# A change to a kernel

A Trainium2 kernel in Tile for eight cores. Each change is traced through the code before it is run; then its result is given, and at the end why.

## The inputs

From the reference program:

~~~python
kernel_name = 'mk_early_fusion_d1_tok_img2048_r4_8fb439'
~~~

The reference program's inputs, by name, type and shape, before any split over the cores:

~~~text
x: bfloat16 [8, 256, 64, 2]
txt: bfloat16 [8, 77, 512]
L0_tok_log_dt: bfloat16 [256]
L0_tok_B_ri: bfloat16 [256, 64, 2]
L0_tok_inv_A_real: bfloat16 [256, 64]
L0_tok_A_imag: bfloat16 [256, 64]
L0_attn_w_qkv: bfloat16 [512, 1536]
L0_attn_w_out: bfloat16 [512, 512]
L0_attn_decay_param: bfloat16 [16]
L0_ffn_w1: bfloat16 [2048, 512]
L0_ffn_b1: bfloat16 [2048]
L0_ffn_gamma: bfloat16 [2048]
L0_ffn_beta: bfloat16 [2048]
L0_ffn_w2: bfloat16 [512, 2048]
L0_ffn_b2: bfloat16 [512]
~~~

## The kernel

This version passes the check below. Parts that the changes do not touch are left out, as marked.

~~~python
from concourse import mybir
from concourse.masks import make_identity
ALL = ("core_a", "core_b", "hbm")
F32 = mybir.dt.float32
BF = mybir.dt.bfloat16
H16 = mybir.dt.float16
ACT = mybir.ActivationFunctionType
OP = mybir.AluOpType
AX = mybir.AxisListType
ENG = mybir.EngineType
GROUPS = [list(range(8))]
LN2 = 0.6931471805599453
TILES = ((0, 128), (128, 128), (256, 77))
# ... lines 14 to 17 left out
        "L0_tok_log_dt": (ALL,),
        "L0_tok_B_ri": (ALL, None, None),
        "L0_tok_inv_A_real": (ALL, None),
        "L0_tok_A_imag": (ALL, None),
        "L0_ffn_w1": (ALL, None),
        "L0_ffn_w2": (None, ALL),
    }
def bc(ap, axis, n):
    v = ap.unsqueeze(axis)
    shape = list(v.shape)
    shape[axis] = n
    return v.broadcast_to(shape)
def kernel(tc, ins, outs):
    nc = tc.nc
    with tc.manual_schedule(engines={ENG.PE, ENG.Activation, ENG.DVE, ENG.SP}):
        body(tc, nc, ins, outs[0])
def body(tc, nc, ins, out):
    V, S, P, T = nc.vector, nc.scalar, nc.gpsimd, nc.tensor
    sb_cm = tc.sbuf_pool(name="sb", bufs=1)
    sb = sb_cm.__enter__()
    ps_cm = tc.psum_pool(name="ps", bufs=2)
    ps = ps_cm.__enter__()
    def bank(tag, shape, dt=F32, name="b"):
        return ps.tile(shape, dt, name=name, tag=tag, bufs=1 if tag in "oj" else 2)
    fp_cm = tc.sbuf_pool(name="fp", bufs=1)
    fp = fp_cm.__enter__()
    s1_cm = tc.sbuf_pool(name="s1", bufs=1)
    s1 = s1_cm.__enter__()
    pA = s1.tile([16, 2, 64], BF, name="pA")
    pL = s1.tile([16, 2], BF, name="pL")
    pI = s1.tile([16, 2, 64], BF, name="pI")
    pB = s1.tile([16, 2, 64, 2], BF, name="pB")
    xin = s1.tile([128, 2, 64, 2], BF, name="xin")
    S.dma_start(out=pL[:], in_=ins["L0_tok_log_dt"].rearrange("(h g) -> h g", g=2))
    nc.sync.dma_start(out=pA[:], in_=ins["L0_tok_inv_A_real"].rearrange("(h g) n -> h g n", g=2))
    S.dma_start(out=pI[:], in_=ins["L0_tok_A_imag"].rearrange("(h g) n -> h g n", g=2))
# ... lines 54 to 60 stand in the diff
    nc.sync.dma_start(out=txn[:], in_=ins["txt"].rearrange("b t d -> (b t) d"))
    decr = s1.tile([1, 16], BF, name="decr")
    nc.sync.dma_start(out=decr[:], in_=ins["L0_attn_decay_param"][:].unsqueeze(0))
    wq = sb.tile([128, 4, 1536], BF, name="wq")
    def load_wq(i):
        return nc.sync.dma_start(out=wq[:, i, :], in_=ins["L0_attn_w_qkv"][128 * i:128 * (i + 1), :])
    load_wq(0)
    load_wq(1)
    b1r = sb.tile([128, 2048], BF, name="b1r")
    b2b = sb.tile([128, 512], BF, name="b2b")
    gam = sb.tile([128, 2048], BF, name="gam")
    bet = sb.tile([128, 2048], BF, name="bet")
    wo = sb.tile([128, 4, 512], BF, name="wo")
    S.preload_act_table_set("natural_log_exp_and_others")
    idb = sb.tile([128, 128], BF, name="idb")
    make_identity(nc, idb[:])
    nln2 = s1.tile([128, 1], F32, name="nln2")
    P.memset(nln2[:], -LN2)
    Z = s1.tile([128, 2, 8, 2, 16], F32, name="Z")
    P.memset(Z[:, 0, 0], 1.0)
    P.memset(Z[:, 1, 0], 0.0)
    onesF = s1.tile([128, 128], F32, name="onesF")
    P.memset(onesF[:], 1.0)
    epst = sb.tile([128, 1], F32, name="epst")
    P.memset(epst[:], 1e-5)
    r1536 = sb.tile([128, 1], F32, name="r1536")
    P.memset(r1536[:], 1536.0)
    mhalf = sb.tile([128, 1], F32, name="mhalf")
# ... lines 89 to 102 stand in the diff
    V.memset(W[64:128, :, 0].rearrange("p r c i h -> p r (c i h)"), 0.0)
    def warm(k):
        jb = bank("j", [128, 512], name="jb")
        for _ in range(k):
            T.matmul(jb[:], idb[:], wq[:, 0, 0:512], start=True, stop=True)
    pLb = s1.tile([16, 2, 64], BF, name="pLb")
    V.tensor_copy(pLb[:], bc(pL[:], 2, 64))
    fA, fL, fI = (t_[:].rearrange("h g n -> h (g n)") for t_ in (pA, pLb, pI))
    fB = pB[:].rearrange("h g n r -> h (g n) r")
    i16 = idb[0:16, 0:16]
    pp1 = bank("a", [128, 2, 16], name="pp1")
    T.matmul(pp1[:, 0], fL, i16, start=True, stop=True)
    T.matmul(pp1[:, 1], fA, i16, start=True, stop=False)
    T.matmul(pp1[:, 1], fL, i16, start=False, stop=True)
    ed = s1.tile([128, 2, 16], F32, name="ed")
    S.activation(ed[:, 1], pp1[:, 1], ACT.Exp, bias=nln2[:])
    S.activation(ed[:, 0], pp1[:, 0], ACT.Exp)
    pp2 = bank("t", [128, 3, 16], BF, name="pp2")
    T.transpose(pp2[:, 0], fI, i16)
    T.transpose(pp2[:, 1], fB[:, :, 0], i16)
    T.transpose(pp2[:, 2], fB[:, :, 1], i16)
    xp = bank("a", [128, 2, 128], BF, name="xp")
    xv = xin[:].rearrange("p g n r -> p (g n) r")
    for r in range(2):
        T.transpose(xp[:, r, :], xv[:, :, r], idb[:])
    ab = s1.tile([128, 2, 16], F32, name="ab")
    S.copy(ab[:], pp2[:, 1:3])
    C = s1.tile([128, 2, 8, 16], F32, name="C")
    S.copy(C[:].rearrange("p r c h -> p (r c h)"), xp[:].rearrange("p r f -> p (r f)"))
    dt = ed[:, 0]
    uz = s1.tile([128, 2, 16], F32, name="uz")
    V.tensor_scalar(uz[:, 0], ed[:, 1], 1.0, None, op0=OP.add, op1=OP.bypass)
    V.scalar_tensor_tensor(uz[:, 1], pp2[:, 0], 0.5, dt, op0=OP.mult, op1=OP.mult)
    sq = s1.tile([128, 2, 16], F32, name="sq")
    V.tensor_tensor(sq[:], uz[:], uz[:], op=OP.mult)
    den = s1.tile([128, 16], F32, name="den")
    V.tensor_tensor(den[:], sq[:, 0], sq[:, 1], op=OP.add)
    V.reciprocal(den[:], den[:])
    t2 = s1.tile([128, 2, 16], F32, name="t2")
    V.scalar_tensor_tensor(t2[:], uz[:], 2.0, bc(den[:], 1, 2), op0=OP.mult, op1=OP.mult)
    V.tensor_scalar(Z[:, 0, 1, 0], t2[:, 0], -1.0, None, op0=OP.add, op1=OP.bypass)
    V.tensor_scalar(Z[:, 1, 1, 0], t2[:, 1], -1.0, None, op0=OP.mult, op1=OP.bypass)
    nsq = [0]
    def csq(o, a):
        nsq[0] += 1
        p0 = s1.tile([128, 2, 16], F32, name=f"sq{nsq[0]}")
        V.tensor_tensor(p0[:], a, a, op=OP.mult)
        V.scalar_tensor_tensor(o[:, 1], a[:, 0], 2.0, a[:, 1], op0=OP.mult, op1=OP.mult)
        V.tensor_tensor(o[:, 0], p0[:, 0], p0[:, 1], op=OP.subtract)
    def cmul(eng, o, a, b, n, m, tag, cj=False):
        p0 = s1.tile([128, 2, n, m], F32, name=f"p0{tag}")
        p1 = s1.tile([128, 2, n, m], F32, name=f"p1{tag}")
        eng.tensor_tensor(p0[:], a, bc(bc(b[:, 0], 1, n), 1, 2), op=OP.mult)
        eng.tensor_tensor(p1[:], a, bc(bc(b[:, 1], 1, n), 1, 2), op=OP.mult)
        o0, o1 = (OP.add, OP.subtract) if cj else (OP.subtract, OP.add)
        eng.tensor_tensor(o[:, 0], p0[:, 0], p1[:, 1], op=o0)
        return eng.tensor_tensor(o[:, 1], p0[:, 1], p1[:, 0], op=o1)
    td = s1.tile([128, 2, 16], F32, name="td")
    P.tensor_tensor(td[:], t2[:], bc(dt, 1, 2), op=OP.mult)
    G = s1.tile([128, 2, 1, 16], F32, name="G")
    cmul(P, G[:], td[:].unsqueeze(2), ab[:], 1, 16, "g")
    Cp = s1.tile([128, 2, 8, 16], BF, name="Cp")
    cp_i = cmul(P, Cp[:], C[:], G[:, :, 0, :], 8, 16, "c")
    asum = s1.tile([128, 2], F32, name="asum")
    junk = s1.tile([128, 1024], BF, name="junk")
    S.activation(junk[:], w1n[:].rearrange("p a d -> p (a d)"), ACT.Abs, accum_out=asum[:, 0:1])
    S.activation(junk[:], w2n[:].rearrange("p a d -> p (a d)"), ACT.Abs, accum_out=asum[:, 1:2])
    psum2 = bank("t", [128, 2], name="psum2")
    T.matmul(psum2[:], onesF[:], asum[:], start=True, stop=True)
    csum = s1.tile([128, 2], F32, name="csum")
    csum_i = S.copy(csum[:], psum2[:])
    tT = sb.tile([128, 4, 77], BF, name="tT")
    ptx = bank("t", [128, 4, 78], BF, name="ptx")
    for i in range(4):
        T.transpose(ptx[:, i, 0:77], txn[:, 128 * i:128 * i + 128], idb[0:77, 0:77])
# ... lines 178 to 193 stand in the diff
            (recv,) = cc.sems
            inc = cc.remote_dma_broadcast_einops(call[:], csum[:], remote_sem=recv, repeat="R p f -> S p R f")
            cc.wait_inc(recv, inc, acquire=[call[:]])
            call_send = cc.last_trigger
    for k in (1, 2):
        csq(Z[:, :, 2 * k, 0], Z[:, :, k, 0])
    csq(Z[:, :, 1, 1], Z[:, :, 4, 0])
    for k in (1, 2):
        csq(Z[:, :, 2 * k, 1], Z[:, :, k, 1])
    PP = s1.tile([128, 2, 8, 16], F32, name="PP")
# ... lines 204 to 215 stand in the diff
    ld = load_wq(2)
    tc.add_manual_dep(ld.ins, pa_i.ins.name,
                      mybir.DependencyInfo(mybir.DependencyClass.Sync, mybir.DependencyReason.DATA),
                      reason="the small gather goes first")
    load_wq(3)
    nc.sync.dma_start(out=wo[:], in_=ins["L0_attn_w_out"].rearrange("(a p) d -> p a d", p=128))
    nc.sync.dma_start(out=b1r[0:2, :], in_=ins["L0_ffn_b1"][:].unsqueeze(0).broadcast_to([2, 2048]))
    nc.sync.dma_start(out=b2b[:], in_=ins["L0_ffn_b2"][:].unsqueeze(0).broadcast_to([128, 512]))
    nc.sync.dma_start(out=gam[:], in_=ins["L0_ffn_gamma"][:].unsqueeze(0).broadcast_to([128, 2048]))
    nc.sync.dma_start(out=bet[:], in_=ins["L0_ffn_beta"][:].unsqueeze(0).broadcast_to([128, 2048]))
    cmul(P, PP[:, :, 3:5], PP[:, :, 1:3], PP[:, :, 2], 2, 16, "pb")
    cmul(P, P16[:, :, 5:8], PP[:, :, 1:4], PP[:, :, 4], 3, 16, "pc")
    for g in range(2):
# ... lines 229 to 238 stand in the diff
        V.tensor_tensor(vp[:, j], bc(Z16[:, ra, :, 1], 2, 8), bc(Z16[:, rb, :, 0], 1, 8), op=OP.mult)
    fl = "p a b h -> p (a b h)"
    for r, o_ in ((0, OP.subtract), (1, OP.add)):
        V.tensor_tensor(V16[:, r, 0].rearrange("p j h -> p (j h)"), vp[:, 2 * r].rearrange(fl),
                        vp[:, 2 * r + 1].rearrange(fl), op=o_)
        S.copy(V16[:, r, 1].rearrange("p j h -> p (j h)"), V16[:, r, 0].rearrange("p j h -> p (j h)"))
    thr = sb.tile([128, 2, 2], F32, name="thr")
    V.tensor_scalar(thr[:, 0], mraw[:], 1e-5, 0.5, op0=OP.max, op1=OP.mult)
    V.tensor_scalar(thr[:, 1], mraw[:], 1e-5, -0.5, op0=OP.max, op1=OP.mult)
    mw = sb.tile([128, 2], F32, name="mw")
    Vw = V16[:].rearrange("p r d j h -> p r (d j) h")
    asrc = sb.tile([128, 8, 4, 16, 2], BF, name="asrc")
    def wgroup(eng, h0, h1):
        hs, nh = slice(h0, h1), h1 - h0
        pr = s1.tile([128, 4, 8, 7, nh], BF, name=f"pr{h0}")
        for j, (ra, rb) in enumerate(((0, 0), (1, 1), (1, 0), (0, 1))):
            eng.tensor_tensor(pr[:, j], bc(Cp[:, ra, :, hs], 2, 7), bc(P16[:, rb, 1:8, hs], 1, 8), op=OP.mult)
        for g in range(2):
            gs = slice(64 * g, 64 * g + 64)
            eng.tensor_tensor(W[gs, 0, g, :, 1:8, hs], pr[gs, 0], pr[gs, 1], op=OP.add)
            eng.tensor_tensor(W[gs, 1, g, :, 1:8, hs], pr[gs, 2], pr[gs, 3], op=OP.subtract)
    kp = [bank("ffot"[b], [128, 4, 2, 8, 8], name=f"kp{b}") for b in range(4)]
    def wmm(b):
        for h in range(4):
            for r in range(2):
                T.matmul(kp[b][:, h].rearrange("p g c i -> p (g c i)"), Vw[:, r, :, 4 * b + h],
                         W[:, r, :, :, :, 4 * b + h].rearrange("p g c i -> p (g c i)"),
                         start=(r == 0), stop=(r == 1))
    def evac(b, par):
        gs = slice(64 * par, 64 * par + 64)
        src = kp[b][gs, :, :, :, par::2].rearrange("p h g c i -> p (h g) c i")
        return asrc[gs, :, :, 4 * b:4 * b + 4, :].rearrange("p c i h g -> p (h g) c i"), src
    wgroup(P, 12, 16)
    wgroup(V, 0, 8)
    wgroup(V, 8, 12)
    st2 = bank("a", [128, 2, 128], name="st2")
    for i in range(4):
# ... lines 276 to 288 stand in the diff
                off = 512 * a + 128 * kd
            else:
                off = 256 * c_ + 128 * hb_
            for u in range(2):
                T.matmul(wp[:, 128 * c_:128 * c_ + 128], sgs[j][u][:, off:off + 128], idb[:],
                         start=(u == 0), stop=(u == 1))
        return wp
    lnst = {}
    def stats_act(t, st):
        n = TILES[t][1]
        mb = fp.tile([128, n], BF, name="mb", tag="mb", bufs=2)
        S.copy(mb[:], st[:, 0, 0:n])
        ms = fp.tile([128, n], F32, name="ms", tag="ms", bufs=2)
        S.activation(ms[:], st[:, 0, 0:n], ACT.Square)
        lnst[t] = (mb, ms, st)
    def hview(t):
        return tT[:] if t == 2 else kTv[:, :, 4 * t:4 * t + 4, :]
    def like(t, ap):
        return ap if t == 2 else ap.rearrange("p i (r h) -> p i r h", r=4)
    def ln_xm(t):
        n = TILES[t][1]
        mb = lnst[t][0]
        xm = fp.tile([128, 4, n], BF, name="xm", tag="xm", bufs=2)
        mv = mb[:] if t == 2 else mb[:].rearrange("p (r h) -> p r h", r=4)
        V.tensor_tensor(like(t, xm[:]), hview(t), bc(mv, 1, 4), op=OP.subtract)
        return xm
    def ln_var(t):
        n = TILES[t][1]
        _, ms, st = lnst[t]
        va = fp.tile([128, n], F32, name="va", tag="va", bufs=2)
        V.tensor_tensor(va[:], st[:, 1, 0:n], ms[:], op=OP.subtract)
        V.tensor_scalar(va[:], va[:], 0.0, None, op0=OP.max, op1=OP.bypass)
        S.activation(va[:], va[:], ACT.Ln, bias=epst[:])
        rs = fp.tile([128, n], BF, name="rs", tag="rs", bufs=2)
        S.activation(rs[:], va[:], ACT.Exp, scale=-0.5)
        return rs
    def ln_xn(t, xm, rs):
        n = TILES[t][1]
        xn = fp.tile([128, 4, n], BF, name="xn", tag="xn", bufs=3)
# ... lines 328 to 338 stand in the diff
    wmm(3)
    wmm(2)
    for b in range(2):
        for par in range(2):
            S.copy(*evac(b, par))
    xm2 = ln_xm(2)
    rs2_ = ln_var(2)
    V.tensor_copy(*evac(3, 0))
    S.copy(*evac(3, 1))
    V.tensor_copy(*evac(2, 0))
    S.copy(*evac(2, 1))
    xn2 = ln_xn(2, xm2, rs2_)
    warm(3)
    kT = sb.tile([128, 8, 128], BF, name="kT")
    with tc.collective(replica_groups=GROUPS, shared_outs=[kT[:]], sems=1, stream="k") as cc:
        (recv,) = cc.sems
        inc = cc.remote_dma_broadcast_einops(kT[:], asrc[:].rearrange("p c i h g -> p c (i h g)"),
                                             remote_sem=recv, rearrange="R P S F -> S P R F")
        cc.wait_inc(recv, inc, acquire=[kT[:]])
        kT_send = cc.last_trigger
    kTv = kT[:].rearrange("p r (i h) -> p i r h", i=4)
    wall = []
    def wsend(j):
        al = sb.tile([128, 8, 1024], BF, name=f"wall{j}")
        with tc.issue_after(kT_send.ins):
            with tc.collective(replica_groups=GROUPS, shared_outs=[al[:]], sems=1, stream=f"w{j}") as cc:
                (recv,) = cc.sems
                inc = cc.remote_dma_broadcast_einops(al[:], wts[j][:].rearrange("p a b -> p (a b)"), remote_sem=recv,
                                                     repeat="R p f -> S p R f")
                cc.wait_inc(recv, inc, acquire=[al[:]])
        wall.append(al)
    class St:
        pass
    tl = [St() for _ in TILES]
    for t, s in enumerate(tl):
# ... lines 374 to 389 stand in the diff
        sqt = fp.tile([128, 4, s.n], BF, name="sqt", tag="sqt", bufs=2)
# ... lines 391 to 459 stand in the diff
        s.ph = bank("a", [s.n, 512], name="ph")
        for i in range(4):
            T.matmul(s.ph[:, 128 * i:128 * i + 128],
                     tT[:, i, :] if s.t == 2 else hK[:, i, 4 * s.t:4 * s.t + 4, :].rearrange("p r h -> p (r h)"),
                     idb[:], start=(i == 0), stop=False, skip_group_check=True)
    def k_ph(s):
        for m in range(4):
            T.matmul(s.ph[:], s.at[:, m, :], wo[:, m, :], start=False, stop=(m == 3), skip_group_check=True)
    def k_bn(s):
        n = s.n
        st = small(n, "st", w=6)
        V.bn_stats(st[:], s.ph[:])
        s.mv = small(n, "mv", w=2)
        V.bn_aggr(s.mv[:], st[:])
        s.rsl = small(n, "rsl")
        P.tensor_scalar(s.rsl[:], s.mv[:, 1:2], 1e-5, 1.0, op0=OP.add, op1=OP.mult)
        P.tensor_tensor(s.rsl[:], s.rsl[:], mhalf[0:n, :], op=OP.pow)
        nm_ = small(n, "nm")
        V.tensor_scalar(nm_[:], s.mv[:, 0:1], -1.0, None, op0=OP.mult, op1=OP.bypass)
        s.cn = f2.tile([n, 512], F32, name="cn", tag="cn", bufs=2)
        S.activation(s.cn[:], s.ph[:], ACT.Identity, bias=nm_[:])
        s.hb = f2.tile([n, 512], F32, name="hb", tag="hb", bufs=3)
        P.tensor_scalar(s.hb[:], s.cn[:], s.mv[:, 0:1], 1.0, op0=OP.add, op1=OP.mult)
        P.tensor_tensor(s.hb[:], s.hb[:], b2b[0:n, :], op=OP.add)
    def k_am(s):
        n = s.n
        am = small(n, "am")
        V.tensor_reduce(am[:], s.cn[:], axis=AX.X, op=OP.max, apply_absolute_value=True)
        m2 = small(n, "m2a")
        V.tensor_scalar(m2[:], am[:], s.rsl[:], 1e-5, op0=OP.mult, op1=OP.max)
        rc = small(n, "rca")
        V.reciprocal(rc[:], m2[:])
        qs = small(n, "qsa")
        V.tensor_scalar(qs[:], rc[:], s.rsl[:], 127.0, op0=OP.mult, op1=OP.mult)
# ... lines 494 to 502 stand in the diff
    def k_xq(s):
        n = s.n
        pt = bank("t", [128, 4, 128], H16, name="pt")
        for i in range(4):
            T.transpose(pt[:, i, 0:n], s.q1[:, 128 * i:128 * i + 128], idh[0:n, 0:n])
        pb = bank("t", [128, 128], BF, name="pb")
        T.transpose(pb[:, 0:n], s.hl[:], idb[0:n, 0:n])
        s.xq = f2.tile([128, 4, n], BF, name="xq", tag="xq", bufs=2)
        V.tensor_scalar(s.xq[:], pt[:, :, 0:n], -1536.0, None, op0=OP.add, op1=OP.bypass)
        s.hlT = f2.tile([128, n], BF, name="hlT", tag="hlT", bufs=2)
        V.tensor_copy(s.hlT[:], pb[:, 0:n])
        s.g = f2.tile([n, 2048], H16, name="g", tag="g", bufs=2)
        s.sa = small(n, "sa", w=4)
        s.s2 = small(n, "s2", w=4)
    def k_f1(s, f):
        pf = bank("f", [s.n, 512], name="pf")
        for i in range(4):
            T.matmul(pf[:].rearrange("p (r f) -> p r f", r=2), s.xq[:, i, :], w1all[:, 2 * f:2 * f + 2, i, :],
                     start=(i == 0), stop=False)
        T.matmul(pf[:], s.hlT[:], b1r[:, 512 * f:512 * f + 512], start=False, stop=True)
        S.activation(s.g[:, 512 * f:512 * f + 512], pf[:], ACT.Gelu, scale=s.dq1[:], accum_out=s.sa[:, f:f + 1])
    def k_sq(s, f):
        jk = f2.tile([s.n, 512], H16, name="jk", tag="jk", bufs=2)
        S.activation(jk[:], s.g[:, 512 * f:512 * f + 512], ACT.Square, accum_out=s.s2[:, f:f + 1])
    def k_ms(s):
        n = s.n
        s.mu = small(n, "mu")
        mm = small(n, "mm")
        vr = small(n, "vr")
        s4 = small(n, "s4")
        V.tensor_reduce(s.mu[:], s.sa[:], axis=AX.X, op=OP.add)
        V.tensor_reduce(s4[:], s.s2[:], axis=AX.X, op=OP.add)
        V.tensor_scalar(s.mu[:], s.mu[:], 1.0 / 2048.0, None, op0=OP.mult, op1=OP.bypass)
        V.tensor_tensor(mm[:], s.mu[:], s.mu[:], op=OP.mult)
        V.scalar_tensor_tensor(vr[:], s4[:], 1.0 / 2048.0, mm[:], op0=OP.mult, op1=OP.subtract)
        s.rs2 = small(n, "rs2")
        P.tensor_scalar(s.rs2[:], vr[:], 0.0, 1e-5, op0=OP.max, op1=OP.add)
        P.tensor_tensor(s.rs2[:], s.rs2[:], mhalf[0:n, :], op=OP.pow)
    def k_y(s):
        n, PC = s.n, (1408, 1408, 1664)[s.t]
        y = s.y = f2.tile([n, 2048], H16, name="y", tag="y", bufs=2)
        V.tensor_scalar(y[:, PC:], s.g[:, PC:], s.mu[:], s.rs2[:], op0=OP.subtract, op1=OP.mult)
        P.tensor_tensor(y[:, PC:], y[:, PC:], gam[0:n, PC:], op=OP.mult)
        P.tensor_tensor(y[:, PC:], y[:, PC:], bet[0:n, PC:], op=OP.add)
        V.tensor_scalar(y[:, 0:PC], s.g[:, 0:PC], s.mu[:], s.rs2[:], op0=OP.subtract, op1=OP.mult)
        V.tensor_tensor(y[:, 0:PC], y[:, 0:PC], gam[0:n, 0:PC], op=OP.mult)
        V.tensor_tensor(y[:, 0:PC], y[:, 0:PC], bet[0:n, 0:PC], op=OP.add)
    def k_am2(s):
        n = s.n
        am = small(n, "am2")
        V.tensor_reduce(am[:], s.y[:], axis=AX.X, op=OP.max, apply_absolute_value=True)
        m2 = small(n, "m2b")
        V.tensor_scalar(m2[:], am[:], 1e-5, None, op0=OP.max, op1=OP.bypass)
        rc = small(n, "rcb")
        V.reciprocal(rc[:], m2[:])
# ... lines 558 to 564 stand in the diff
        c0 = 1024 * hf
        if s.t == 2:
            V.tensor_scalar(s.q2[:, c0:c0 + 1024], s.y[:, c0:c0 + 1024], s.qs2[:], 1536.0, op0=OP.mult, op1=OP.add)
        else:
            S.activation(s.q2[:, c0:c0 + 1024], s.y[:, c0:c0 + 1024], ACT.Identity, bias=r1536[0:s.n, :],
                         scale=s.qs2[:])
    def k_pg(s, hf):
        n = s.n
        pg = bank("t", [128, 8, 128], H16, name="pg")
        for i in range(8):
            c0 = 128 * (8 * hf + i)
            T.transpose(pg[:, i, 0:n], s.q2[:, c0:c0 + 128], idh[0:n, 0:n])
        V.tensor_scalar(s.gq[:, 8 * hf:8 * hf + 8, :], pg[:, :, 0:n], -1536.0, None, op0=OP.add, op1=OP.bypass)
    def k_po(s, hf):
        if hf == 0:
            s.po = bank("o", [s.n, 512], name="po")
        for i in range(8 * hf, 8 * hf + 8):
            T.matmul(s.po[:], s.gq[:, i, :], w2all[:, i, :], start=(i == 0), stop=(i == 15))
    def k_out(s):
        t, t0, n = s.t, s.t0, s.n
        ot = f2.tile([n, 512], BF, name="ot", tag="ot", bufs=2)
        V.scalar_tensor_tensor(ot[:], s.po[:], s.dq2[:], s.hb[:], op0=OP.mult, op1=OP.add)
        og = f2.tile([n, 8, 512], BF, name="og", tag="og", bufs=3)
        with tc.collective(replica_groups=GROUPS, shared_outs=[og[:]], sems=1, stream=f"o{t}") as cc:
            (recv,) = cc.sems
            inc = cc.remote_dma_broadcast_einops(og[:], ot[:], remote_sem=recv, repeat="R p f -> S p R f")
# ... lines 591 to 613 stand in the diff
    V.tensor_scalar(mw[:], mraw[:], 1e-5, None, op0=OP.max, op1=OP.bypass)
    imw = sb.tile([128, 2], F32, name="imw")
    V.reciprocal(imw[:], mw[:])
    s1_cm.__exit__(None, None, None)
    f2_cm = tc.sbuf_pool(name="f2", bufs=1, reuse_waits="tile")
    f2 = f2_cm.__enter__()
    hls = []
    for n in (128, 128, 77):
# ... lines 622 to 691 stand in the diff
    k_f1(B, 2)
    k_sq(B, 1)
    k_f1(B, 3)
    k_sq(B, 2)
    k_sq(B, 3)
    k_f1(X, 0)
    k_ms(B)
    k_am2(A)
    k_f1(X, 1)
    k_sq(X, 0)
    k_q2(A, 0)
    k_f1(X, 2)
    k_q2(A, 1)
    k_sq(X, 1)
    k_f1(X, 3)
    k_sq(X, 2)
    k_sq(X, 3)
    k_y(B)
    warm(2)
    k_pg(A, 0)
    k_pg(A, 1)
    k_ms(X)
    k_po(A, 0)
    k_po(A, 1)
    k_am2(B)
    k_q2(B, 0)
    k_q2(B, 1)
    k_y(X)
    k_out(A)
    warm(6)
    k_pg(B, 0)
    k_pg(B, 1)
    k_po(B, 0)
    k_po(B, 1)
    k_am2(X)
    warm(6)
    k_q2(X, 0)
    k_pg(X, 0)
    k_q2(X, 1)
    warm(2)
    k_pg(X, 1)
    k_po(X, 0)
    k_po(X, 1)
    k_out(B)
    k_out(X)
# ... lines 737 to 740 left out
~~~

## The check

Each version is built for the chip and then run in the instruction-level simulator with its race detector on. The run must end, and the outputs must be finite and agree with the reference within bounds. A version can fail by a data race, a semaphore race, a deadlock, NaN or inf, wrong values, a read of memory that it has not written, or a refusal by the build. The simulator fills memory that was never written with NaN and refuses most reads of bytes that still belong to an earlier tile. Tile gives a tile its slot at its first write; tiles of one tag take their slots in the order in which the code first writes them, while other ready work may be reordered; a deadlock over slots is found when the kernel is built.

## Change 1, to the kernel above

~~~diff
--- before.py
+++ after.py
@@ -54,7 +54,7 @@
     nc.sync.dma_start(out=pB[:], in_=ins["L0_tok_B_ri"].rearrange("(h g) n r -> h g n r", g=2))
     nc.sync.dma_start(out=xin[:], in_=ins["x"].rearrange("c (h g) n r -> (c h) g n r", g=2))
     w1n = s1.tile([128, 2, 512], BF, name="w1n")
-    w2n = s1.tile([128, 4, 256], BF, name="w2n")
+    w2n = sb.tile([128, 4, 256], BF, name="w2n")
     nc.sync.dma_start(out=w1n[:], in_=ins["L0_ffn_w1"].rearrange("(a p) d -> p a d", p=128))
     nc.sync.dma_start(out=w2n[:], in_=ins["L0_ffn_w2"].rearrange("(a p) f -> p a f", p=128))
     txn = s1.tile([77, 512], BF, name="txn")
@@ -89,14 +89,19 @@
     P.memset(mhalf[:], -0.5)
     idh = sb.tile([128, 128], H16, name="idh")
     P.tensor_copy(idh[:], idb[:])
+    ndel = sb.tile([128, 128], F32, name="ndel")
+    P.iota(ndel[:], pattern=[[-1, 128]], base=0, channel_multiplier=1, allow_small_or_imprecise_dtypes=True)
+    P.tensor_scalar(ndel[:], ndel[:], 0.0, 1.0, op0=OP.min, op1=OP.mult)
+    ntp1 = sb.tile([128, 128], F32, name="ntp1")
+    P.iota(ntp1[:], pattern=[[-1, 128]], base=-1, channel_multiplier=0, allow_small_or_imprecise_dtypes=True)
+    mrow = sb.tile([128, 1], F32, name="mrow")
+    P.memset(mrow[:], 0.0)
+    P.affine_select(out=mrow[:], in_=mrow[:], compare_op=OP.is_ge, fill=-30000.0, base=-127, pattern=[[0, 1]],
+                    channel_multiplier=1)
     onesD = sb.tile([128, 128], BF, name="onesD")
     P.memset(onesD[:], 1.0 / 512.0)
     ones1 = sb.tile([1, 128], BF, name="ones1")
     P.memset(ones1[:], 1.0)
-    sel = sb.tile([128, 28], BF, name="sel")
-    P.memset(sel[:], 0.0)
-    for q in range(4):
-        P.memset(sel[32 * q:32 * q + 32, 12 + q:13 + q], 1.0)
     V.memset(b1r[:], 0.0)
     W = s1.tile([128, 2, 2, 8, 8, 16], BF, name="W")
     V.memset(W[0:64, :, 1].rearrange("p r c i h -> p r (c i h)"), 0.0)
@@ -178,16 +183,10 @@
     S.copy(tT[:], ptx[:, :, 0:77])
     sqt2 = fp.tile([128, 4, 77], BF, name="sqt2")
     S.activation(sqt2[:], tT[:], ACT.Square)
-    selT = sb.tile([16, 4, 128], BF, name="selT")
-    pselT = bank("t", [16, 4, 128], BF, name="pselT")
-    for m in range(4):
-        T.transpose(pselT[:, m, :], sel[:, 12 - 4 * m:28 - 4 * m], idb[:])
-    S.copy(selT[:], pselT[:])
     pdec = bank("t", [128, 16], name="pdec")
     T.matmul(pdec[:], ones1[:], decr[:], start=True, stop=True)
-    dec = sb.tile([128, 4], F32, name="dec")
-    for q in range(4):
-        S.activation(dec[32 * q:32 * q + 32, :], pdec[32 * q:32 * q + 32, q::4], ACT.Exp, scale=-1.0)
+    lnd = sb.tile([128, 16], F32, name="lnd")
+    S.activation(lnd[:], pdec[:], ACT.Exp, scale=-1.0)
     call = s1.tile([128, 8, 2], F32, name="call")
     with tc.issue_after(cp_i.ins):
         with tc.collective(replica_groups=GROUPS, shared_outs=[call[:]], sems=1, stream="s") as cc:
@@ -204,12 +203,11 @@
     csq(PP[:, :, 1], Z[:, :, 4, 1])
     Zm = Z[:].rearrange("p r b c h -> p r b (c h)")
     cmul(V, Zm[:, :, 3:4], Zm[:, :, 2:3], Zm[:, :, 1], 1, 32, "z3")
-    V.tensor_scalar(dec[:], dec[:], 1.0, None, op0=OP.add, op1=OP.bypass)
+    V.tensor_scalar(lnd[:], lnd[:], 1e30, 1.0, op0=OP.min, op1=OP.add)
     Z16 = s1.tile([128, 2, 8, 2, 16], H16, name="Z16")
     Z16m = Z16[:].rearrange("p r b c h -> p r b (c h)")
     S.copy(Z16[:, :, 0:5].rearrange("p r b c h -> p r (b c h)"), Z[:, :, 0:5].rearrange("p r b c h -> p r (b c h)"))
     cmul(V, Z16m[:, :, 5:8], Zm[:, :, 1:4], Zm[:, :, 4], 3, 32, "z5")
-    V.reciprocal(dec[:], dec[:])
     P16 = s1.tile([128, 2, 8, 16], H16, name="P16")
     with tc.issue_after(call_send.ins):
         pa_i = cmul(P, PP[:, :, 2:3], PP[:, :, 1:2], PP[:, :, 1], 1, 16, "pa")
@@ -229,10 +227,21 @@
         gs = slice(64 * g, 64 * g + 64)
         for r in range(2):
             S.copy(W[gs, r, g, :, 0, :], Cp[gs, r])
+    S.activation(lnd[:], lnd[:], ACT.Ln)
+    MM = sb.tile([128, 16, 128], BF, name="MM")
+    EE = sb.tile([128, 16, 128], BF, name="EE")
+    def mexp(h0, h1):
+        for h in range(h0, h1):
+            S.activation(MM[:, h, :], ndel[:], ACT.Exp, scale=lnd[:, h:h + 1])
+    def eexp(h0, h1):
+        for h in range(h0, h1):
+            S.activation(EE[:, h, :], ntp1[:], ACT.Exp, bias=mrow[:], scale=lnd[:, h:h + 1])
+    mexp(0, 2)
     S.copy(P16[:, :, 1:5, :], PP[:, :, 1:5, :])
     mraw = s1.tile([128, 2], F32, name="mraw")
     for j in range(2):
         S.activation(junk[:, 0:8], call[:, :, j], ACT.Identity, scale=1.0 / (2048 * 512), accum_out=mraw[:, j:j + 1])
+    mexp(2, 9)
     V16 = s1.tile([128, 2, 2, 64, 16], H16, name="V16")
     vp = s1.tile([128, 4, 8, 8, 16], H16, name="vp")
     for j, (ra, rb) in enumerate(((0, 0), (1, 1), (0, 1), (1, 0))):
@@ -276,13 +285,14 @@
         T.matmul(st2[:, 0, 0:77], onesD[:], tT[:, i, :], start=(i == 0), stop=(i == 3))
     for i in range(4):
         T.matmul(st2[:, 1, 0:77], onesD[:], sqt2[:, i, :], start=(i == 0), stop=(i == 3))
-    sgs = [[s1.tile([128, 1024], BF, name=f"sg{j}{u}") for u in range(2)] for j in range(2)]
+    sgs = [[sb.tile([128, 1024], BF, name=f"sg{j}{u}") for u in range(2)] for j in range(2)]
     wts = [sb.tile([128, 2, 512], BF, name=f"wt{j}") for j in range(2)]
-    def sign(j, u):
-        wn = (w1n, w2n)[j]
-        S.activation(sgs[j][u][:], wn[:].rearrange("p a d -> p (a d)"), ACT.Sign, bias=thr[:, u, j:j + 1])
+    def sign(j):
+        wn = (w1n, w2n)[j][:].rearrange("p a d -> p (a d)")
+        V.tensor_scalar(sgs[j][0][:], wn, thr[:, 0, j:j + 1], None, op0=OP.is_gt, op1=OP.bypass)
+        V.tensor_scalar(sgs[j][1][:], wn, thr[:, 1, j:j + 1], -1.0, op0=OP.is_lt, op1=OP.mult)
     def wtrans(j, hb_):
-        wp = bank("f" if j else "t", [128, 512], name="wp")
+        wp = bank("f" if hb_ else "o", [128, 512], name="wp")
         for c_ in range(4):
             if j == 0:
                 kd, a = 2 * hb_ + c_ // 2, c_ % 2
@@ -328,11 +338,9 @@
         V.tensor_tensor(xn[:], xm[:], bc(rs[:], 1, 4), op=OP.mult)
         return xn
     stats_act(2, st2)
-    D0 = {}
-    for n in (128, 77):
-        D0[n] = sb.tile([128, 4, 2, n], F32, name=f"D0{n}")
-        S.copy(D0[n][:].rearrange("p m s n -> p m (s n)"), bc(dec[:], 2, 2 * n))
-        P.memset(D0[n][:, :, :, 0], 0.0)
+    mexp(9, 16)
+    P.affine_select(out=MM[:], in_=MM[:], compare_op=OP.is_ge, fill=0.0, base=0, pattern=[[0, 16], [1, 128]],
+                    channel_multiplier=-1)
     warm(28)
     wmm(0)
     wmm(1)
@@ -374,16 +382,14 @@
         s.t, (s.t0, s.n) = t, TILES[t]
     tl[2].xn = xn2
     def proj(s, j, nm, tag="a"):
-        b_ = bank(tag, [128, 4, s.n], name=nm)
-        for m in range(4):
-            for i in range(4):
-                T.matmul(b_[:, m, :], wq[:, i, 512 * j + 128 * m:512 * j + 128 * m + 128], s.xn[:, i, :],
-                         start=(i == 0), stop=(i == 3))
+        b_ = bank(tag, [s.n, 512], name=nm)
+        for i in range(4):
+            T.matmul(b_[:], s.xn[:, i, :], wq[:, i, 512 * j:512 * j + 512], start=(i == 0), stop=(i == 3))
         return b_
     def phi_act(s, b_, nm):
-        r = fp.tile([128, 4, s.n], BF, name=f"r{nm}", tag=f"r{nm}", bufs=2)
+        r = fp.tile([s.n, 512], BF, name=f"r{nm}", tag=f"r{nm}", bufs=2)
         S.activation(r[:], b_[:], ACT.Relu)
-        e = fp.tile([128, 4, s.n], BF, name=f"e{nm}", tag=f"e{nm}", bufs=2)
+        e = fp.tile([s.n, 512], BF, name=f"e{nm}", tag=f"e{nm}", bufs=2)
         S.activation(e[:], b_[:], ACT.Exp)
         return e, r
     def k_sqt(s):
@@ -391,69 +397,89 @@
         V.tensor_tensor(like(s.t, sqt[:]), hview(s.t), hview(s.t), op=OP.mult)
         s.sqt = sqt
     def k_stats(s):
-        st = bank("t", [128, 2, 128], name="st")
+        st = s.st = bank("t", [128, 2, 128], name="st")
         hv = hview(s.t)
         for i in range(4):
             T.matmul(st[:, 0, 0:s.n], onesD[:], hv[:, i], start=(i == 0), stop=(i == 3))
         for i in range(4):
             T.matmul(st[:, 1, 0:s.n], onesD[:], s.sqt[:, i, :], start=(i == 0), stop=(i == 3))
-        stats_act(s.t, st)
-    def k_norm(s):
+    def k_mb(s):
+        stats_act(s.t, s.st)
+    def k_xm(s):
         s.xm = ln_xm(s.t)
+    def k_rs(s):
         s.rs = ln_var(s.t)
     def k_xn(s):
         s.xn = ln_xn(s.t, s.xm, s.rs)
-    def k_k(s):
-        s.ke = phi_act(s, proj(s, 1, "kps"), "k")
-    def k_v(s):
+    def k_kp(s):
+        s.kps = proj(s, 1, "kps")
+    def k_ka(s):
+        s.ke = phi_act(s, s.kps, "k")
+    def k_vp(s):
         s.vps = proj(s, 2, "vps")
-    def k_q(s):
-        e, r = phi_act(s, proj(s, 0, "qps", "o" if s.t == 2 else "f"), "q")
-        s.qx = fp.tile([128, 4, s.n], BF, name="qx", tag="qx", bufs=3)
-        s.qe = e, r
+    def k_qp(s):
+        s.qps = proj(s, 0, "qps", "f")
+    def k_qa(s):
+        s.qe = phi_act(s, s.qps, "q")
+        s.qx = fp.tile([s.n, 16, 32], BF, name="qx", tag="qx", bufs=3)
     def k_phq(s):
         e, r = s.qe
         V.tensor_scalar(e[:], e[:], 1.0, None, op0=OP.min, op1=OP.bypass)
-        P.tensor_tensor(s.qx[:], e[:], r[:], op=OP.add)
+        P.tensor_tensor(s.qx[:].rearrange("p h d -> p (h d)"), e[:], r[:], op=OP.add)
+    hd = "p (h d) -> p h d"
+    def k_kk(s):
+        s.kk = fp.tile([s.n, 16, 2, 32], BF, name="kk", tag="kk", bufs=3)
+        e, r = s.ke
+        V.scalar_tensor_tensor(s.kk[:, :, 0, :], e[:].rearrange(hd, h=16), 1.0, r[:].rearrange(hd, h=16),
+                               op0=OP.min, op1=OP.add)
     def k_kv(s):
-        s.kk = fp.tile([128, 4, 2, s.n], F32, name="kk", tag="kk", bufs=2)
-        e, r = s.ke
-        V.scalar_tensor_tensor(s.kk[:, :, 0, :], e[:], 1.0, r[:], op0=OP.min, op1=OP.add)
-    def k_kv2(s):
-        V.tensor_tensor(s.kk[:, :, 1, :], s.kk[:, :, 0, :], s.vps[:], op=OP.mult)
-    prev = [None]
-    def k_scan(s):
-        n = s.n
-        if prev[0] is not None:
-            cr = fp.tile([128, 4, 2], F32, name="cr", tag="cr", bufs=2)
-            V.tensor_tensor(cr[:], prev[0], bc(dec[:], 2, 2), op=OP.mult)
-            V.tensor_tensor(s.kk[:, :, :, 0], s.kk[:, :, :, 0], cr[:], op=OP.add)
-        s.ss = fp.tile([128, 4, 2, n], BF, name="ss", tag="ss", bufs=2)
-        ms_ = "p m s n -> p (m s n)"
-        V.tensor_tensor_scan(s.ss[:].rearrange(ms_), D0[n][:].rearrange(ms_), s.kk[:].rearrange(ms_), 0.0,
-                             op0=OP.mult, op1=OP.add)
-        prev[0] = s.ss[:, :, :, n - 1]
-        s.num = fp.tile([128, 4, n], BF, name="num", tag="num", bufs=2)
-        P.tensor_tensor(s.num[:], s.qx[:], s.ss[:, :, 1, :], op=OP.mult)
+        V.tensor_tensor(s.kk[:, :, 1, :], s.kk[:, :, 0, :], s.vps[:].rearrange(hd, h=16), op=OP.mult)
+    def k_S(s, hf):
+        n = s.n
+        if hf == 0:
+            s.S = [bank("t", [n, 8, 64], name=f"S{u}") for u in range(2)]
+        for h in range(8):
+            T.matmul(s.S[hf][:, h, :], MM[0:n, 8 * hf + h, 0:n], s.kk[:, 8 * hf + h].rearrange("p s d -> p (s d)"),
+                     start=True, stop=(s.t == 0), skip_group_check=True)
+    def k_E(s, hf):
+        n, pv = s.n, tl[s.t - 1]
+        for h in range(8):
+            T.matmul(s.S[hf][:, h, :], EE[:, 8 * hf + h, 0:n], pv.S16[:, 8 * hf + h].rearrange("p s d -> p (s d)"),
+                     start=False, stop=True, skip_group_check=True)
+    def k_Sev(s, hf):
+        if hf == 0:
+            s.S16 = fp.tile([s.n, 16, 2, 32], BF, name="S16", tag="S16", bufs=2)
+        S.copy(s.S16[:, 8 * hf:8 * hf + 8].rearrange("p h s d -> p h (s d)"), s.S[hf][:])
     def k_den(s):
-        t1 = fp.tile([128, 4, s.n], BF, name="t1", tag="t1", bufs=2)
-        V.tensor_tensor(t1[:], s.qx[:], s.ss[:, :, 0, :], op=OP.mult)
-        s.pden = bank("t", [16, s.n], name="pden")
+        n = s.n
+        s.num = fp.tile([n, 16, 32], BF, name="num", tag="num", bufs=2)
+        P.tensor_tensor(s.num[:], s.qx[:], s.S16[:, :, 1, :], op=OP.mult)
+        t1 = fp.tile([n, 16, 32], BF, name="t1", tag="t1", bufs=2)
+        V.tensor_tensor(t1[:], s.qx[:], s.S16[:, :, 0, :], op=OP.mult)
+        dn = fp.tile([n, 16], F32, name="dn", tag="dn", bufs=2)
+        V.tensor_reduce(dn[:], t1[:], axis=AX.X, op=OP.add)
+        V.tensor_scalar(dn[:], dn[:], 1e-6, None, op0=OP.max, op1=OP.bypass)
+        s.rden = fp.tile([n, 16], F32, name="rden", tag="rden", bufs=2)
+        V.reciprocal(s.rden[:], dn[:])
+    def k_at(s):
+        n = s.n
+        at = fp.tile([n, 16, 32], BF, name="at", tag="at", bufs=2)
+        V.tensor_tensor(at[:], s.num[:], bc(s.rden[:], 2, 32), op=OP.mult)
+        pat = bank("o", [128, 4, 128], BF, name="pat")
+        atf = at[:].rearrange("p h d -> p (h d)")
         for m in range(4):
-            T.matmul(s.pden[:], sel[:, 12 - 4 * m:28 - 4 * m], t1[:, m, :], start=(m == 0), stop=(m == 3))
-    def k_rden(s):
-        dn = fp.tile([16, s.n], F32, name="dn", tag="dn", bufs=2)
-        V.tensor_scalar(dn[:], s.pden[:], 1e-6, None, op0=OP.max, op1=OP.bypass)
-        S.activation(dn[:], dn[:], ACT.Ln)
-        rden = fp.tile([16, s.n], BF, name="rden", tag="rden", bufs=2)
-        S.activation(rden[:], dn[:], ACT.Exp, scale=-1.0)
-        s.rden = rden
-        s.prd = bank("o" if s.t == 2 else "t", [128, 4, s.n], name="prd")
+            T.transpose(pat[:, m, 0:n], atf[:, 128 * m:128 * m + 128], idb[0:n, 0:n])
+        s.at = fp.tile([128, 4, n], BF, name="atT", tag="atT", bufs=2)
+        S.copy(s.at[:], pat[:, :, 0:n])
+    def k_ph0(s):
+        s.ph = bank("a", [s.n, 512], name="ph")
+        for i in range(4):
+            T.matmul(s.ph[:, 128 * i:128 * i + 128],
+                     tT[:, i, :] if s.t == 2 else hK[:, i, 4 * s.t:4 * s.t + 4, :].rearrange("p r h -> p (r h)"),
+                     idb[:], start=(i == 0), stop=False, skip_group_check=True)
+    def k_ph(s):
         for m in range(4):
-            T.matmul(s.prd[:, m, :], selT[:, m, :], rden[:], start=True, stop=True)
-    def k_at(s):
-        s.at = fp.tile([128, 4, s.n], BF, name="at", tag="at", bufs=2)
-        V.tensor_tensor(s.at[:], s.num[:], s.prd[:], op=OP.mult)
+            T.matmul(s.ph[:], s.at[:, m, :], wo[:, m, :], start=False, stop=(m == 3), skip_group_check=True)
     def small(n, nm, dt_=F32, w=1):
         return fp.tile([n, w], dt_, name=nm, tag=nm, bufs=3)
     def k_ph0(s):
@@ -494,9 +520,9 @@
         s.q1 = f2.tile([n, 512], H16, name="q1", tag="q1", bufs=2)
         S.activation(s.q1[:], s.cn[:], ACT.Identity, bias=r1536[0:n, :], scale=qs[:])
         iv = small(n, "iv")
-        V.tensor_scalar(iv[:], rc[:], imw[0:n, 0:1], 254.0, op0=OP.mult, op1=OP.mult)
+        V.tensor_scalar(iv[:], rc[:], imw[0:n, 0:1], 127.0, op0=OP.mult, op1=OP.mult)
         s.dq1 = small(n, "dqa")
-        V.tensor_scalar(s.dq1[:], m2[:], mw[0:n, 0:1], 0.5 / 127.0, op0=OP.mult, op1=OP.mult)
+        V.tensor_scalar(s.dq1[:], m2[:], mw[0:n, 0:1], 1.0 / 127.0, op0=OP.mult, op1=OP.mult)
         s.hl = hls[s.t]
         V.tensor_copy(s.hl[:, 0:1], iv[:])
         V.tensor_tensor(s.hl[:, 1:2], iv[:], s.hl[:, 0:1], op=OP.subtract)
@@ -558,7 +584,7 @@
         s.qs2 = small(n, "qsb")
         V.tensor_scalar(s.qs2[:], rc[:], 127.0, None, op0=OP.mult, op1=OP.bypass)
         s.dq2 = small(n, "dqb")
-        V.tensor_scalar(s.dq2[:], m2[:], mw[0:n, 1:2], 0.5 / 127.0, op0=OP.mult, op1=OP.mult)
+        V.tensor_scalar(s.dq2[:], m2[:], mw[0:n, 1:2], 1.0 / 127.0, op0=OP.mult, op1=OP.mult)
         s.q2 = f2.tile([n, 2048], H16, name="q2", tag="q2", bufs=2)
         s.gq = f2.tile([128, 16, n], BF, name="gq", tag="gq", bufs=2)
     def k_q2(s, hf):
@@ -591,23 +617,39 @@
             cc.wait_inc(recv, inc, acquire=[og[:]])
         nc.sync.dma_start(out=out[:, t0:t0 + n, :].rearrange("b p d -> p b d"), in_=og[:])
     A, B, X = tl
-    for j in range(2):
-        for u in range(2):
-            sign(j, u)
-    k_k(X)
-    k_q(X)
+    def wcopy(j, h_):
+        S.copy(wts[j][:, h_], wps[j][h_][:])
+    sign(0)
+    k_kp(X)
+    eexp(0, 5)
+    wps = [[], []]
+    wps[0].append(wtrans(0, 0))
+    k_qp(X)
+    wps[0].append(wtrans(0, 1))
+    k_vp(X)
+    wcopy(0, 0)
     k_sqt(A)
     k_sqt(B)
     k_stats(A)
-    k_v(X)
+    k_stats(B)
+    warm(3)
+    wcopy(0, 1)
+    wsend(0)
+    k_mb(A)
+    sign(1)
+    k_xm(A)
+    k_ka(X)
+    k_mb(B)
+    k_rs(A)
+    k_xm(B)
+    k_qa(X)
+    k_xn(A)
+    k_rs(B)
+    k_kk(X)
+    k_xn(B)
+    k_phq(X)
     k_kv(X)
-    k_phq(X)
-    k_norm(A)
-    k_stats(B)
-    k_xn(A)
-    k_norm(B)
-    k_kv2(X)
-    k_xn(B)
+    eexp(5, 7)
     hK = sb.tile([128, 4, 8, 32], BF, name="hK")
     for t_ in range(2):
         P.tensor_copy(hK[:, :, 4 * t_:4 * t_ + 4, :], kTv[:, :, 4 * t_:4 * t_ + 4, :])
@@ -622,70 +664,78 @@
         h_ = fp.tile([n, 128], BF, name=f"hl{len(hls)}")
         P.memset(h_[:], 0.0)
         hls.append(h_)
-    k_k(A)
-    k_q(A)
-    k_v(A)
+    k_kp(A)
+    k_ka(A)
+    k_vp(A)
+    k_qp(A)
+    k_kk(A)
+    k_qa(A)
     k_kv(A)
+    k_kp(B)
     k_phq(A)
-    k_kv2(A)
-    k_scan(A)
-    k_k(B)
-    k_q(B)
-    k_v(B)
-    wps = [[wtrans(j, 0), wtrans(j, 1)] for j in range(2)]
-    for j in range(2):
-        for h_ in range(2):
-            S.copy(wts[j][:, h_], wps[j][h_][:])
-    wsend(0)
+    k_S(A, 0)
+    k_Sev(A, 0)
+    k_S(A, 1)
+    k_Sev(A, 1)
+    k_ka(B)
+    k_vp(B)
+    k_qp(B)
+    k_kk(B)
+    k_qa(B)
+    k_ph0(A)
+    k_den(A)
+    k_kv(B)
+    k_phq(B)
+    k_S(B, 0)
+    eexp(7, 16)
+    k_at(A)
+    k_E(B, 0)
+    k_S(B, 1)
+    k_E(B, 1)
+    k_Sev(B, 0)
+    k_Sev(B, 1)
+    k_ph(A)
+    k_bn(A)
+    dummy = fp.tile([1, 1], F32, name="dummy")
+    S.activation(dummy[:], EE[0:1, 15, 0:1], ACT.Gelu)
+    k_ph0(B)
+    k_den(B)
+    k_am(A)
+    wps[1] += [wtrans(1, 0), wtrans(1, 1)]
+    wcopy(1, 0)
+    wcopy(1, 1)
     wsend(1)
     w1all = wall[0][:].rearrange("p r (k f) -> p r k f", k=4)
     w2all = wall[1][:].rearrange("p r (b d) -> p (r b) d", b=2)
-    k_den(A)
-    k_kv(B)
-    k_phq(B)
-    k_kv2(B)
-    warm(2)
-    k_rden(A)
-    warm(3)
-    k_ph0(A)
-    warm(3)
-    k_scan(B)
-    k_at(A)
-    k_ph(A)
-    k_den(B)
-    k_scan(X)
-    warm(3)
-    k_bn(A)
-    k_rden(B)
-    k_ph0(B)
-    k_den(X)
-    warm(2)
-    k_am(A)
-    k_rden(X)
-    dummy = fp.tile([1, 1], F32, name="dummy")
-    S.activation(dummy[:], X.rden[0:1, 0:1], ACT.Gelu)
     k_xq(A)
+    k_f1(A, 0)
     k_at(B)
     k_ph(B)
+    k_S(X, 0)
+    k_E(X, 0)
+    k_S(X, 1)
+    k_E(X, 1)
+    k_Sev(X, 0)
+    k_Sev(X, 1)
+    k_f1(A, 1)
+    k_bn(B)
+    k_den(X)
+    k_am(B)
+    k_f1(A, 2)
+    k_ph0(X)
+    k_xq(B)
     k_at(X)
-    k_ph0(X)
-    k_f1(A, 0)
+    k_f1(A, 3)
     k_ph(X)
-    k_bn(B)
-    k_am(B)
     k_bn(X)
-    k_f1(A, 1)
     k_sq(A, 0)
-    k_xq(B)
-    k_f1(A, 2)
+    k_f1(B, 0)
     k_am(X)
     k_sq(A, 1)
-    k_f1(A, 3)
     k_sq(A, 2)
-    k_f1(B, 0)
+    k_f1(B, 1)
     k_sq(A, 3)
     k_xq(X)
-    k_f1(B, 1)
     k_ms(A)
     k_y(A)
     k_sq(B, 0)
~~~

### Trace

1. Hunks in order.
 - `w2n` moves from pool `s1` to `sb`.
 - New `sb` tiles `ndel`, `ntp1`, `mrow`; `sel` goes.
 - `selT` and its bank "t" tile go; `dec` becomes `lnd` [128,16].
 - `lnd` gets min and add; the reciprocal goes.
 - `MM`, `EE` [128,16,128] BF are filled by `mexp` and `eexp`.
 - `sgs` moves to `sb`; `sign` moves to the Vector engine; `wp` uses tags "o" and "f".
 - `D0` goes; `MM` is masked.
 - Projections become token-major; the scan is replaced by `k_S`, `k_E`, `k_Sev`; `k_den`, `k_at` are rewritten.
 - Constants 254 and 0.5/127 become 127 and 1/127.
 - The call order is rewritten.

2. Decay tables. `ndel` is p-i, then min 0: for p=0, i=0,1,127 it holds 0,-1,-127; for p=127 it holds 0 throughout. `lnd` is Exp(-x), capped at 1e30, plus 1, then Ln, so ln(1+e^-x), which is positive. `MM` is exp(lnd·ndel), the decay to the power i-p. The select keeps i-p >= 0. `ntp1` is -(i+1); `mrow` keeps 0 only where p-127 >= 0, else -30000. So `EE` is zero except in row 127, which holds decay^(i+1). With row 127 of `pv.S16` as the previous state, the algebra is that of the carried scan.

3. Removed names. Is `dec`, `sel`, `selT` or `D0` still read? Their readers were `k_den`, `k_rden`, `k_scan`, all replaced in the same hunk. The dummy Gelu now reads `EE[0:1, 15, 0:1]`, written by `eexp(7, 16)`, which is called earlier. `k_ph0` is defined twice with identical bodies, so the second definition changes nothing.

4. Signs. Old: Sign(w+t)+Sign(w-t) gives 2, 0, -2, hence the 0.5 in the scales. New: `is_gt` with thr 0 gives 1; `is_lt` with thr 1, times -1.0, gives -1. The sum is ±1 or 0, and 254 to 127 and 0.5/127 to 1/127 follow. Each `[P,1]` scalar is F32 and starts at partition 0 like its input. `sign(1)` and `wtrans(1, ...)` read `w2n` and `sgs` in `sb`, so the closing of `s1` does not take them away.

5. PSUM tags: can slots block? Tag "o": kp2, wp(0,0), pat A, wp(1,0), pat B, pat X, then po. kp2 is evacuated before wp(0,0); `wcopy(0, 0)` frees wp(0,0); the copy in `k_at(A)` frees pat A; `wcopy(1, 0)` precedes `k_at(B)`. Tag "f": kp0, kp1, qps X, wp(0,1), qps A, qps B, wp(1,1), pf. qps X is read by `k_qa(X)` before `k_qp(A)`, and wp(0,1) is copied before `k_qp(B)`. Tag "t", from kp3 to `k_S(X, 1)`: kp3, st A, st B, S A0, A1, B0, B1, pt A, pb A, S X0, X1. S A0 is evacuated before `k_S(B, 0)` and S B0 before `k_xq(A)`. Tag "a", from st2 on: st2, kps X, vps X, kps A, vps A, kps B, vps B, ph A, ph B, ph X. vps X is read by `k_kv(X)` before `k_vp(A)`; kps B by `k_ka(B)` before `k_ph0(A)`; vps B by `k_kv(B)` before `k_ph0(B)`. No cycle appears.

6. SBUF slots with few buffers. `S16` has bufs=2: X takes A's slot, and A is read by `k_E(B, 0)`, `k_E(B, 1)` and `k_den(A)`, all earlier in the code. `kk` and `qx` have three. These close.

7. Space. Summing the printed tiles gives roughly 94 KB in `sb`, 44 KB in `fp` and 76 KB in `f2`: about 214,100 bytes with each small tile padded to 32, and about 212,200 unpadded. The limit is stated only as approximately 208 KiB, 212,992 bytes. The growth is about 10.5 KB, mainly `MM`, `EE`, `sgs` and `w2n`. The printed lines do not fix the exact allowance, so a refusal for space remains a serious possibility.

8. Operand legality. `k_kv` has one PSUM input (`vps`) and one in SBUF. `P.tensor_tensor` in `k_den` reads `qx` and `S16`, both in SBUF. `pat` is BF with BF inputs and even, unit-step runs. `dn` is F32. `S` is [n,8,64] F32, 2048 bytes, exactly one bank. No illegal operand is seen.

9. Accumulation for A. `k_S(A, 0)` issues h=0..7, each `start=True, stop=(s.t == 0)`. Each writes 64 columns: h=0 at 0..63, h=3 at 192..255, h=7 at 448..511. Each is a single-matmul group. Clearing bits does not clear data, so `k_Sev(A, 0)` reads all eight correctly.

10. Accumulation for B. `k_S(B, 0)` issues the same eight with `start=True, stop=False`; later `k_E(B, 0)` adds with `start=False`. Do the bits for heads 0 to 6 survive until then? The Trainium skill's PSUM page says that a first matmul clears the written-bits of the whole 2 KiB bank over the quadrants written, whichever columns it names. h=0 sets columns 0..63. h=1 clears the entire bank and sets 64..127. h=3 leaves only 192..255. h=7 leaves only 448..511.

11. `k_E(B, 0)` then runs. For h=0, columns 0..63 have clear bits, so the matmul overwrites: the local sum MM·kk is lost, and only the carry EE·S16 remains. h=3 behaves likewise. h=7 finds its bits set and adds correctly. `S[1]` repeats this, so heads 0..6 and 8..14 of B keep only the decayed state of A's last token. `skip_group_check=True` removes the group check, so it does not stop this.

12. Could another order save it? The matmuls are issued on one engine, all eight of a half before its `k_E`, under `manual_schedule`. The same page says that matmuls start and complete in program order. `k_ph0`, with `start=(i == 0)` and later columns at `start=False`, relies on the same whole-bank clear.

13. Consequence. `k_Sev(B, 0)` copies the truncated sums to `S16`, both key and value parts. `k_den(B)` and `k_at(B)` divide one by the other, so attention for tokens 128..255 ignores their own tile in 14 of 16 heads. X repeats the loss and also takes B's wrong row 127 as its carry. The numbers stay finite: `dn` is floored at 1e-6, and numerator and denominator come from the same positive weights.

14. Weighing. The lost local term follows from printed lines on every schedule that is built. The space total could refuse the build earlier, but it rests on an approximate limit. Slots, signs, decay tables and operand rules closed. The forecast is that the run ends with finite values for B and X that differ from the reference.

Verdict before the run: it gives wrong values (chance of passing: 4 in 100).

### Result

The version was refused by the build.

~~~text
ValueError: Not enough space for pool "f2" with 74.5 kb per partition, max_allocated=0 in MemoryType.SB. There was 73.21875 kb per partition left
Pool allocated at kernel.py:776
~~~

## Trying a fix

Step 7 named the space risk: `f2` needs 74.5 kb, 73.21875 kb remain, so 1.28125 kb is missing. `sgs[0]`, moved to `sb`, is last read before `s1` closes; returning it frees 4 kb. Step 10 found the second fault: only head 0 may clear each `k_S` bank.

~~~diff
--- before.py
+++ after.py
@@ -286,5 +286,5 @@
     for i in range(4):
         T.matmul(st2[:, 1, 0:77], onesD[:], sqt2[:, i, :], start=(i == 0), stop=(i == 3))
-    sgs = [[sb.tile([128, 1024], BF, name=f"sg{j}{u}") for u in range(2)] for j in range(2)]
+    sgs = [[(s1, sb)[j].tile([128, 1024], BF, name=f"sg{j}{u}") for u in range(2)] for j in range(2)]
     wts = [sb.tile([128, 2, 512], BF, name=f"wt{j}") for j in range(2)]
     def sign(j):
@@ -441,5 +441,5 @@
         for h in range(8):
             T.matmul(s.S[hf][:, h, :], MM[0:n, 8 * hf + h, 0:n], s.kk[:, 8 * hf + h].rearrange("p s d -> p (s d)"),
-                     start=True, stop=(s.t == 0), skip_group_check=True)
+                     start=(h == 0), stop=(s.t == 0), skip_group_check=True)
     def k_E(s, hf):
         n, pv = s.n, tl[s.t - 1]
~~~

The two returned tiles leave 77.21875 kb for `f2`, while `s1` no longer holds `w2n` or `sgs[1]` and stays well below its limit. Head 0 clears the bank; the other heads overwrite clear, disjoint columns, and `k_E` adds where bits are set. Rounding through the bf16 `MM`, `EE` and `S16`, or a slot cycle among the left-out lines, remains possible. Both known faults close, so a pass is likely. Chance of passing: 82 in 100.

The patched version passed the check.

The run confirms that the build accepts the space and that the patched version, which was not run on a chip, agrees with the reference. It tested both hunks together, so the `k_S` hunk alone is not proven. The patch removes the space fault and, by the written-bits rule, the `k_S` fault. It takes back only the move of `sgs[0]` to `sb` and lowers no `bufs`. `w2n` could go back to `s1` as well, since `sign(1)`, its last reader, comes before `s1` closes; the space total does not need it.

## Why change 1 failed

A pool must fit in what the pools open at its allocation leave; the refusal itself states this rule. Before the change `w2n` and all of `sgs` lay in `s1`, which is closed before `f2` opens, and by the count of the printed tiles 85,504 bytes were left for `f2`. The change makes `sb` and `fp` together 10,528 bytes larger, of which the moved `w2n` and `sgs` are 10,240. That leaves 74,976 bytes, the message's 73.21875 kb, while `f2` still needs 76,288.

The second fault rests on the Trainium skill's PSUM page: a first matmul clears the written-bits of its whole bank, and a later matmul without that flag overwrites wherever a bit is clear. The carried scan on the Vector engine kept its sums out of PSUM.

On a chip. The build refuses this version, so no program exists and nothing reaches a chip.

The trace in hindsight. Step 7 went wrong. It reached "about 214,100 bytes with each small tile padded to 32", above its own 212,992, then set an unpadded total beside it and left the matter open. Padding was not open: Tile pads SBUF tiles to 32 bytes per partition. Only the padded figure counted, and the Trainium skill's SBUF page gives 224 less 16 KiB for trn2, marked approximate. The message's overshoot of 1,312 bytes is close to the trace's 1,108. Taken as it stood, the padded total pointed to the refusal.

Step 14 then ranked a run-time fault above a refusal that comes before any run.

Steps 9 to 13, on `start=True` for every head, follow the skill's PSUM page, but no run shows their effect: the first version was never built, and the patched version writes `start=(h == 0)`.

Two smaller slips decided nothing. Step 8 calls the runs of `pat` even, but for X `n` is 77, so `pat[:, m, 0:n]` is an odd run; by the skill's PSUM page the half-word after it is zeroed, and that is column 77, which is never read. Step 3's list of readers is short: the transposes into `pselT` also read `sel`, and the add, the reciprocal and the `D0` copies also read `dec`; other hunks remove or replace those lines.

To carry over. When a change adds tiles to a pool that stays open, or moves them there from one that is closed early, add up in padded bytes each later pool together with every pool open when it is allocated, and treat a total above the limit as a refusal ahead of any run-time fault.
